# A change to a kernel

A Trainium2 kernel in raw Bass. Each change is traced through the code before it is run; then its result is given, and at the end why.

## The inputs

The reference program's inputs, by name, type and shape:

~~~text
x: float32 [64, 128, 128]
ctx_2048: float32 [64, 77, 256]
mask_S_fk1: float32 [128]
mask_S_fk0: float32 [128]
L0_xattn_wq: float32 [128, 128]
L0_xattn_wk: float32 [256, 32]
L0_xattn_wv: float32 [256, 32]
L0_xattn_wo: float32 [128, 128]
L0_xattn_norm_w: float32 [128]
L1_xattn_Wq: float32 [128, 1024]
L1_xattn_Wk: float32 [256, 1024]
L1_xattn_Wv: float32 [256, 1024]
L1_xattn_Wo: float32 [1024, 128]
L1_xattn_bo: float32 [128]
L1_xattn_token_indices_A: int32 [2]
L1_xattn_token_indices_B: int32 [2]
L2_xattn_wq: float32 [128, 128]
L2_xattn_wk: float32 [256, 32]
L2_xattn_wv: float32 [256, 32]
L2_xattn_wo: float32 [128, 128]
L2_xattn_norm_w: float32 [128]
L3_xattn_Wq: float32 [128, 1024]
L3_xattn_Wk: float32 [256, 1024]
L3_xattn_Wv: float32 [256, 1024]
L3_xattn_Wo: float32 [1024, 128]
L3_xattn_bo: float32 [128]
L3_xattn_token_indices_A: int32 [2]
L3_xattn_token_indices_B: int32 [2]
~~~

## The kernel

This version passes the check below. Parts that the changes do not touch are left out, as marked.

~~~python
from contextlib import ExitStack
import numpy as np
import concourse.bass as bass
from concourse import mybir
ALU = mybir.AluOpType
ACT = mybir.ActivationFunctionType
AX_X = mybir.AxisListType.X
F32 = mybir.dt.float32
F16 = mybir.dt.float16
BF16 = mybir.dt.bfloat16
I32 = mybir.dt.int32
P = 128
H = 16
# ... lines 14 to 22 left out
HI, LO = 0, 1
def build(nc, x_d, ctx_d, mask_a_d, mask_b_d, gqa_w, mha_w, out_d):
    B, T, D = x_d.shape
    S, C = ctx_d.shape[1:]
    KC = C // P
    GD = D // H
    KVG = gqa_w[0]["wk"].shape[1] // GD
    R = H // KVG
    INNER = mha_w[0]["Wq"].shape[1]
    MD = INNER // H
    NOC = INNER // P
    HPC = P // MD
    HS = H * S
    BANK = 512
# ... lines 37 to 39 left out
    W_GQA = 16.0
    W_M = 16.0
    W_V = 64.0
# ... lines 43 to 65 left out
    HEADS_O = 7
    O_PARTS = [(0, 2 * HEADS_O), (2 * HEADS_O, H)]
# ... lines 68 to 105 left out
        it, j = it + j // SLOTS, j % SLOTS
# ... lines 107 to 113 left out
    BLOCKS = -(-HS // P)
    G_BLOCKS = [(0, CUT // P), (CUT // P, BLOCKS)]
    BLOCK_HEADS = [(c * P // S, min(HS, (c + 1) * P) - 1) for c in range(BLOCKS)]
    BLOCK_HEADS = [(h0, last // S + 1) for h0, last in BLOCK_HEADS]
    PIECE = [sum(h1 - h0 for h0, h1 in BLOCK_HEADS[:c]) for c in range(BLOCKS + 1)]
    VGROUPS = KVG + max(h1 - h0 for h0, h1 in BLOCK_HEADS) - 1
    VW = GD + 1
# ... lines 121 to 123 left out
    def part(m):
# ... lines 125 to 151 left out
    RING = 3
# ... lines 153 to 157 left out
    def ring_before(it, n, use):
        order = [u for q in range(n - 3, n + 1) for u in ring_uses(q)]
        place = len(order) - len(ring_uses(n)) + ring_uses(n).index(use) - RING
# ... lines 161 to 180 left out
    with ExitStack() as ctx:
# ... lines 182 to 185 left out
        def sem(name):
            return ctx.enter_context(nc.semaphore(name))
# ... lines 188 to 191 left out
        wq_r = [sb(f"wq_r{n}", [P, 2, R, KVG, 4, GD], F16) for n in range(2)]
        wk_r = [sb(f"wk_r{n}", [P, 2, KC, KVG, 4, GD], F16) for n in range(2)]
        wv_g = [sb(f"wv_g{n}", [P, 2, KC, VGROUPS * GD], F16) for n in range(2)]
        wo_g = [sb(f"wo_g{n}", [P, 2, D], F16) for n in range(2)]
        m_w = [sb(f"m_w{n}", [P, 2, H, KC, D], F16) for n in range(2)]
        wv_m = [sb(f"wv_m{n}", [P, 2, KC, INNER], F16) for n in range(2)]
        wo_m = [sb(f"wo_m{n}", [P, 2, NOC, D], F16) for n in range(2)]
        norm_w = sb("norm_w", [P, 2], F32)
        bo = sb("bo", [P, 2], F32)
        taken = [0]
        def in_arena(width, dt):
            words = width if dt == F32 else (width + 1) // 2
            view = arena[:, taken[0]:taken[0] + words]
            taken[0] += words
            assert taken[0] <= ARENA
            return view if dt == F32 else view.bitcast(dt)[:, 0:width]
        st_wq = in_arena(INNER, F32)
        st_wk = in_arena(KC * INNER, F32).rearrange("p (k n) -> p k n", k=KC)
        st_wv = in_arena(KC * INNER, F32).rearrange("p (k n) -> p k n", k=KC)
        st_wo = in_arena(NOC * D, F32).rearrange("p (k n) -> p k n", k=NOC)
        wq_t = in_arena(NOC * D, F32).rearrange("p (a b) -> p a b", a=NOC)
        wk_t = in_arena(NOC * C, F32).rearrange("p (a b) -> p a b", a=NOC)
        st_gq = in_arena(2 * D, F32).rearrange("p (n d) -> p n d", n=2)
        st_go = in_arena(2 * D, F32).rearrange("p (n d) -> p n d", n=2)
        st_gk = in_arena(2 * KC * KVG * GD, F32).rearrange("p (n k d) -> p n k d", n=2, k=KC)
# ... lines 217 to 222 stand in the diff
        flat_f, head_f = in_arena(BLOCKS, F32), in_arena(H + 1, F32)
        from_head = in_arena(BLOCKS * (H + 1), F32).rearrange("p (c h) -> p c h", c=BLOCKS)
        in_head = in_arena(BLOCKS * H, F32).rearrange("p (c h) -> p c h", c=BLOCKS)
        taken[0] = 0
        p_tm = in_arena(2 * H * T, F16).rearrange("p (k a h t) -> p k a h t", k=2, a=2, t=T)
        p_tg = [in_arena(2 * (b1 - b0) * T, F16).rearrange("p (a b t) -> p a b t", a=2, t=T) for b0, b1 in G_BLOCKS]
        o_s = in_arena(2 * NOC * P, F16).rearrange("p (a n) -> p a n", a=2)
        o_t = in_arena(2 * NOC * T, F16).rearrange("p (a c t) -> p a c t", a=2, t=T)
        o_n = in_arena(NOC * P, F32)
        g_s = [in_arena(4 * HS, F16).rearrange("p (a t h s) -> p a t h s", a=2, t=2, s=S) for n in range(2)]
# ... lines 233 to 240 left out
        part_i = sb("part_i", [P, 1], I32)
# ... lines 242 to 246 left out
        key_i = sb("key_i", [P, S], I32)
        flat_i = sb("flat_i", [P, BLOCKS], I32)
        head_i = sb("head_i", [P, H + 1], I32)
        key_f = sb("key_f", [P, S], F32)
# ... lines 251 to 293 left out
        og_view = o_ps[:, 0, 0:H * VW]
        SS_COL = HS + 8
        om_main = o_ps[:, :, 0:HEADS_O * (MD + 1)].rearrange("p b (h d) -> p b h d", d=MD + 1)
        def om_rest(b):
            return ring[:, b, P:P + (H - 2 * HEADS_O) * (MD + 1)].rearrange("p (b h d) -> p b h d", b=1, d=MD + 1)
        V_COL = P
        X_IN, CT_IN = slice(0, T), slice(P, P + KC * S)
        sems = {name: sem(name) for name in PER_ITEM}
        load_x = [sem(f"load_x{n}") for n in range(STREAMS)]
        load_c = [sem(f"load_c{n}") for n in range(STREAMS)]
# ... lines 304 to 311 stand in the diff
        ident_ready = sem("ident_ready")
        split_gqa = sem("split_gqa")
        split_vo = sem("split_vo")
# ... lines 315 to 327 stand in the diff
            def load_mha(n):
                if n:
# ... lines 330 to 339 stand in the diff
                sp.dma_start(mask_r[row:row + 3, 0, :],
                             d.rearrange("(a t) -> a t", a=1).to_broadcast([3, T])).then_inc(load_small, 16)
                n_small += 1
            for n in range(2):
                for row, d in ((0, mha_w[n]["tok_a"]), (3, mha_w[n]["tok_b"])):
                    sp.dma_start(tok_i[row:row + 3, 2 * n, :],
                                 d.rearrange("(a t) -> a t", a=1).to_broadcast([3, 2])).then_inc(load_small, 16)
                sp.dma_start(tok_i[0:6, 2 * n + 1, :],
                             mha_w[n]["tok_b"].rearrange("(a t) -> a t", a=1).to_broadcast([6, 2])).then_inc(load_small, 16)
                sp.dma_start(norm_w[:, n:n + 1], gqa_w[n]["norm_w"].rearrange("(p a) -> p a", a=1)).then_inc(load_small, 16)
                sp.dma_start(bo[:, n:n + 1], mha_w[n]["bo"].rearrange("(p a) -> p a", a=1)).then_inc(load_small, 16)
                sp.dma_start(st_gq[:, n, :], gqa_w[n]["wq"]).then_inc(load_small, 16)
                sp.dma_start(st_gk[:, n, :, :], gqa_w[n]["wk"].rearrange("(k p) n -> p k n", p=P)).then_inc(load_small, 16)
                sp.dma_start(st_gv[:, n, :, :], gqa_w[n]["wv"].rearrange("(k p) n -> p k n", p=P)).then_inc(load_small, 16)
                sp.dma_start(st_go[:, n, :], gqa_w[n]["wo"]).then_inc(load_small, 16)
# ... lines 355 to 415 left out
            def pair(it, n):
# ... lines 417 to 434 left out
            for it in range(1, NIT):
                for n in range(PAIRS):
                    pair(it, n)
            for n in range(TAIL):
                pair(NIT, n)
            for st in range(STREAMS):
                sp.wait_ge(stored[st], 16 * (NIT + 1))
        @block.gpsimd
        def _(pool):
            pool.memset(ident[:, :], 0.0).then_inc(pool_step, 1)
# ... lines 445 to 457 stand in the diff
            pool.memset(p_sm[:, :, :, :, S:P].rearrange("p k a h s -> p (k a h) s"), 0.0).then_inc(consts_pool, 1)
            pool.memset(p_sg[1][:, :, HS - CUT:], 0.0).then_inc(consts_pool, 1)
            pool.memset(zeros[:, :], 0.0).then_inc(consts_pool, 1)
            pool.memset(picks[:, :], 0.0).then_inc(pool_step, 1)
            pool.memset(log_w[:, :], float(np.log(W_P))).then_inc(consts_pool, 1)
            for n in range(2):
                pool.memset(v_gqa[n][:, :, :, :], 0.0).then_inc(pool_step, 1)
                pool.memset(v_tile[n][:, :, :, :], 0.0).then_inc(pool_step, 1)
            pool.memset(v_fourth[:, :, :, :], 0.0).then_inc(consts_pool, 1)
            for n in range(STREAMS):
                pool.memset(y_out[n][:, n // 4 * (D // 2):(n // 4 + 1) * (D // 2)], 0.0).then_inc(stored[n], 16)
            pool.wait_ge(pool_step, 6)
            for n in range(2):
                pool.memset(v_gqa[n][0:S, :, HI, GD:VW], 1.0).then_inc(consts_pool, 1)
                pool.memset(v_tile[n][0:S + PART, HI, :, MD:MD + 1], 1.0).then_inc(consts_pool, 1)
            pool.wait_ge(ident_ready, 1)
            pool.tensor_scalar(ident_y[:, :], ident[:, :], 1.0 / Y_SCALE, None, ALU.mult).then_inc(consts_pool, 1)
# ... lines 475 to 480 stand in the diff
                if is_gqa(j):
                    sq = x_sq[j // 2 % 2]
                    pool.tensor_tensor(sq[:, :], x_f[st][:, :], x_f[st][:, :], ALU.mult).then_inc(sems["sq_f32"], 1)
                    pool.wait_ge(sems["sq_hi"], at("sq_hi", it, j, 1))
                    pool.wait_ge(sems["sq_f32"], at("sq_f32", it, j, 1))
                    pool.tensor_tensor(x_sp[st][:, LO, :], sq[:, :], x_sp[st][:, HI, :], ALU.subtract).then_inc(sems["sq"], 1)
                else:
                    n = layer(j) // 2
                    pool.tensor_tensor(x_b[st][:, :], x_f[st][:, :], bo[:, n:n + 1].to_broadcast([P, T]), ALU.add).then_inc(sems["xb"], 1)
                pool.tensor_copy(x_s[st][:, HI, :], x_f[st][:, :]).then_inc(sems[x + "hi"], 1)
                pool.wait_ge(sems[x + "hi"], at(x + "hi", it, j, 1))
                pool.tensor_tensor(x_s[st][:, LO, :], x_f[st][:, :], x_s[st][:, HI, :], ALU.subtract).then_inc(sems[x + "lo"], 1)
            def context_parts(it, g):
                c = ctx_four[stream(g) // 4]
                pool.wait_ge(sems["ct_lo"], at("ct_lo", it, g, 1))
                for n, (a, e) in enumerate(PART_OF):
                    piece = c[:, :, :, 3, a:e].rearrange("p a k s -> p (a k) s")
                    ins = pool.tensor_tensor(c[:, :, :, n, S:S + e - a].rearrange("p a k s -> p (a k) s"), piece,
                                             ones_h[:, :].unsqueeze(2).to_broadcast([P, 2 * KC, e - a]), ALU.mult)
                ins.then_inc(sems["ct_parts"], 1)
# ... lines 501 to 504 left out
            def low_part(it, j, k):
                if is_gqa(j):
                    a, e = G_COLS[k]
                    pool.wait_ge(sems["pg_hi"], at("pg_hi", it, j, k + 1))
                    pool.tensor_tensor(p_sg[k][:, LO, 0:e - a], probs_g[:, a:e], p_sg[k][:, HI, 0:e - a],
                                       ALU.subtract).then_inc(sems["pg_lo"], 1)
# ... lines 511 to 513 left out
                pool.tensor_tensor(p_sm[:, k, LO, :, 0:S], probs_m[:, hs, :], p_sm[:, k, HI, :, 0:S],
                                   ALU.subtract).then_inc(sems["pm_lo"], 1)
            def spread_keys(it, g):
# ... lines 517 to 520 left out
                pool.tensor_tensor(k_bd[:, :, :], k_mix[:, :].unsqueeze(1).to_broadcast(width),
                                   group_mask[:, :].unsqueeze(2).to_broadcast(width), ALU.mult).then_inc(sems["kb"], 1)
            def pack_values(it, g):
# ... lines 524 to 526 left out
                pool.tensor_tensor(v_packed[g // 2 % 2][:, :, :, :].rearrange("p n a d -> p n (a d)"), v_all[:, :, :],
                                   piece_mask[:, :].unsqueeze(2).to_broadcast([P, PIECE[-1], 2 * VW]), ALU.mult).then_inc(sems["vp"], 1)
            def low_turned(it, g):
                pool.wait_ge(sems["ot_copy"], at("ot_copy", it, g, 1))
                pool.tensor_tensor(o_tg[:, LO, :], o_tf[:, :], o_tg[:, HI, :], ALU.subtract).then_inc(sems["ot_lo"], 1)
            def low_out(it, m):
                pool.wait_ge(sems["o_hi"], at("o_hi", it, m, 1))
                pool.tensor_tensor(o_s[:, LO, :], o_n, o_s[:, HI, :], ALU.subtract).then_inc(sems["o_lo"], 1)
            def pair(it, n):
# ... lines 536 to 556 left out
                    low_part(it, m, 0)
                    low_part(it, m, 1)
            for n in range(-3, PAIRS):
                pair(0, n)
            for it in range(1, NIT):
                for n in range(PAIRS):
                    pair(it, n)
            for n in range(TAIL):
                pair(NIT, n)
        @block.scalar
        def _(act):
# ... lines 568 to 595 stand in the diff
                b = ring_bank(n, ("ct", g, 0))
                act.wait_ge(sems["ct_raw"], at("ct_raw", it, g, 1))
                high(x_f[stream(g)][:, :], ring[:, b, X_IN], 1.0).then_inc(sems["xg_f32"], 1)
            def normalise_rest(it, n, m):
                act.wait_ge(sems["om_rcp"], at("om_rcp", it, m, 2))
                act.wait_ge(sems["om_norm"], at("om_norm", it, m, 1))
                for h in range(*O_PARTS[1]):
                    ins = act.activation(o_n[:, h * MD:(h + 1) * MD], om_rest(ring_bank(n, ("ot", m - 1, 0)))[:, 0, h - O_PARTS[1][0], 0:MD],
                                         ACT.Copy, scale=den_r[:, H + h:H + h + 1])
                ins.then_inc(sems["om_norm"], 1)
            def squares(it, g):
# ... lines 607 to 609 left out
            def turn_context(it, n, g):
# ... lines 611 to 613 left out
                high(ctx_t[stream(g)][:, HI], ring[:, b, CT_IN].rearrange("p (k s) -> p k s", s=S), 1.0).then_inc(sems["ct_hi"], 1)
# ... lines 615 to 624 left out
            def picked_values(it, n, g):
# ... lines 626 to 629 left out
                high(v_all[:, :, :].rearrange("p n d -> p (n d)"), ring[:, b, 0:PIECE[-1] * 2 * VW], 1.0).then_inc(sems["vp_copy"], 1)
# ... lines 631 to 646 left out
            def queries(it, n, g):
# ... lines 648 to 651 left out
                high(q_hi[:, :, :], ring[:, b, :].rearrange("p (r t) -> p r t", t=T), 1.0).then_inc(sems["q_hi"], 1)
# ... lines 653 to 659 left out
            def high_g(it, g, k):
# ... lines 661 to 664 left out
                high(p_sg[k][:, HI, 0:e - a], probs_g[:, a:e], 1.0).then_inc(sems["pg_hi"], 1)
# ... lines 666 to 672 left out
            def high_m(it, m, k):
# ... lines 674 to 677 left out
                high(p_sm[:, k, HI, :, 0:S], probs_m[:, hs, :], 1.0).then_inc(sems["pm_hi"], 1)
            def high_out(it, m):
# ... lines 680 to 682 left out
                high(o_s[:, HI, :], o_n, 1.0).then_inc(sems["o_hi"], 1)
            def turned(it, n, g):
# ... lines 685 to 690 left out
                high(o_tg[:, HI, :], ring[:, b, 0:T], 1.0).then_inc(sems["ot_hi"], 1)
                high(o_tf[:, :], ring[:, b, 0:T], 1.0).then_inc(sems["ot_copy"], 1)
            def last_layer(it, n, m):
# ... lines 694 to 697 left out
                high(y_out[st][:, :], ring[:, b, 0:D], Y_SCALE).then_inc(sems["out"], 1)
            def pair(it, n):
# ... lines 700 to 748 left out
            for n in range(TAIL):
                pair(NIT, n)
        @block.vector
        def _(dve):
            def low(out, in_, scale, hi):
                return dve.scalar_tensor_tensor(out=out, in0=in_, scalar=scale, in1=hi, op0=ALU.mult, op1=ALU.subtract)
            def mixed(out, hi, minus_low_rows, raw):
                return dve.scalar_tensor_tensor(out=out, in0=hi, scalar=minus_low_rows, in1=raw, op0=ALU.mult, op1=ALU.add)
            steps = [0]
            def step(ins):
# ... lines 759 to 782 stand in the diff
                for n, (bits, keep) in enumerate(((shift, 1), (shift + 1, 1), (shift + 2, KVG - 1))):
                    step(dve.tensor_scalar(bits_i[:, n:n + 1], part_i[:, :], bits, keep, ALU.logical_shift_right, ALU.bitwise_and))
                step(dve.tensor_copy(bits_f[:, :], bits_i[:, :]))
# ... lines 786 to 791 stand in the diff
                    step(dve.tensor_tensor(row_sel[:, k:k + 1], row_sel[:, k:k + 1], row_sel[:, 4:5], ALU.add))
                step(dve.tensor_scalar(row_sel[:, 3:4], part_f[0:6, 0:1], 3.0, None, ALU.is_lt))
                tok_flat = tok_f[:, :, :].rearrange("p a b -> p (a b)")
                wrap_flat = tok_w[:, :, :].rearrange("p a b -> p (a b)")
                step(dve.tensor_copy(tok_flat, tok_i[:, :, :].rearrange("p a b -> p (a b)")))
                step(dve.tensor_scalar(wrap_flat, tok_flat, 0.0, float(S), ALU.is_lt, ALU.mult))
                step(dve.tensor_tensor(tok_flat, tok_flat, wrap_flat, ALU.add))
                for a in range(4):
                    for b in range(2):
                        step(dve.tensor_scalar(hit[:, a, b, :], key_f[0:6, :], tok_f[:, a, b:b + 1], None, ALU.is_equal))
                    step(dve.tensor_tensor(hit_any[:, a, :], hit[:, a, 0, :], hit[:, a, 1, :], ALU.max))
            def pieces():
                step(dve.tensor_copy(flat_f[:, :], flat_i[:, :]))
                step(dve.tensor_copy(head_f[:, :], head_i[:, :]))
                wide = [P, BLOCKS, H + 1]
                step(dve.tensor_tensor(from_head[:, :, :], flat_f[:, :].unsqueeze(2).to_broadcast(wide),
                                       head_f[:, :].unsqueeze(1).to_broadcast(wide), ALU.is_ge))
                step(dve.tensor_tensor(in_head[:, :, :], from_head[:, :, 0:H], from_head[:, :, 1:H + 1], ALU.subtract))
                for c, (h0, h1) in enumerate(BLOCK_HEADS):
                    dve.tensor_copy(piece_mask[:, PIECE[c]:PIECE[c + 1]], in_head[:, c, h0:h1]).then_inc(dve_step, 1)
                    steps[0] += 1
                dve.wait_ge(dve_step, steps[0])
            def bias_factors():
# ... lines 815 to 823 left out
                step(dve.tensor_copy(mask_p[:, 0, :], m[2]))
                step(dve.tensor_tensor(m[3], m[2], mask_p[:, 0, :], ALU.subtract))
                step(dve.tensor_copy(mask_p[:, 1, :], m[3]))
                step(dve.tensor_tensor(m[4], m[3], mask_p[:, 1, :], ALU.subtract))
                step(dve.tensor_copy(mask_p[:, 2, :], m[4]))
                step(dve.tensor_scalar(m[5], mask_p[:, 0, :], row_sel[:, 0:1], None, ALU.mult))
                step(dve.scalar_tensor_tensor(out=m[6], in0=mask_p[:, 1, :], scalar=row_sel[:, 1:2], in1=m[5], op0=ALU.mult, op1=ALU.add))
                step(dve.scalar_tensor_tensor(out=bias_l[0:6, :], in0=mask_p[:, 2, :], scalar=row_sel[:, 2:3], in1=m[6], op0=ALU.mult, op1=ALU.add))
                for k in range(1, 3):
                    step(dve.tensor_copy(bias_l[32 * k:32 * k + 6, :], bias_l[0:6, :]))
# ... lines 834 to 842 stand in the diff
                        dve.tensor_copy(wq_r[n][:, LO, r], gq_s[:, n, LO].rearrange("p (g r a d) -> p r g a d", g=KVG, r=R, a=1)[:, r].to_broadcast([P, KVG, 4, GD])).then_inc(dve_ready, 1)
                    for kc in range(KC):
                        dve.tensor_copy(wk_r[n][:, LO, kc], gk_s[:, n, LO, kc].rearrange("p (g a d) -> p g a d", g=KVG, a=1).to_broadcast([P, KVG, 4, GD])).then_inc(dve_ready, 1)
# ... lines 846 to 867 stand in the diff
                low(ctx_t[st][:, LO], ring[:, b, CT_IN].rearrange("p (k s) -> p k s", s=S), 1.0, ctx_t[st][:, HI]).then_inc(sems["ct_lo"], 1)
            def keys_values(it, n, g):
                v, b = v_gqa[g // 2 % 2], ring_bank(n, ("kv", g, 0))
                dve.wait_ge(sems["kv_hi"], at("kv_hi", it, g, 1))
                if exists(it, g - 2):
                    dve.wait_ge(sems["kb"], at("kb", it, g - 2, 1))
                mixed(k_mix[:, :], k_hi[:, :], minus_low[:, 0:1], ring[:, b, 0:S])
                low(v[0:S, :, LO, 0:GD], ring[0:S, b, V_COL:V_COL + VGROUPS * GD].rearrange("p (g d) -> p g d", d=GD), 1.0,
                    v[0:S, :, HI, 0:GD]).then_inc(sems["kv_lo"], 1)
            def queries(it, n, g):
# ... lines 878 to 880 left out
            def folded(it, n, m, k):
# ... lines 882 to 884 left out
                dve.tensor_tensor(both[LO], ring[:, b, 0:(h1 - h0) * 2 * S].rearrange("p (h t s) -> p h t s", t=2, s=S),
                                  both[HI], ALU.subtract).then_inc(sems["g_lo"], 1)
            def values(it, n, m, k):
# ... lines 888 to 890 left out
                low(v[0:r, LO, hs, 0:MD], ring[0:r, b, :].rearrange("p (h d) -> p h d", d=MD), 1.0, v[0:r, HI, hs, 0:MD]).then_inc(sems["v_lo"], 1)
            def maximum_g(it, g):
                r = g // 2 % 2
                dve.wait_ge(sems["sg_raw"], at("sg_raw", it, g, 1))
                dve.tensor_scalar(ms[:, r:r + 1], sc_flat[:, SS_COL:SS_COL + 1], SS_MUL, SS_ADD, ALU.mult, ALU.add).then_inc(sems["ms"], 1)
# ... lines 896 to 900 left out
            def shift(out, hs, done):
                dve.tensor_tensor(out, s_view[:, hs, :], row_max[:, hs].unsqueeze(2).to_broadcast([P, hs.stop - hs.start, S]),
                                  ALU.subtract).then_inc(done, 1)
            def shift_g(it, g):
# ... lines 905 to 907 left out
                shift(shifted_g.rearrange("p (h s) -> p h s", s=S), slice(0, H), sems["sg_sub"])
# ... lines 909 to 914 left out
            def normalise_g(it, g):
# ... lines 916 to 918 left out
                dst = o_ng[:, :].rearrange("p (g r d) -> p r g d", r=R, d=GD)
                if exists(it, g - 2):
                    dve.wait_ge(sems["ot_raw"], at("ot_raw", it, g - 2, 1))
                dve.reciprocal(r, o[:, :, :, GD:VW]).then_inc(sems["og_rcp"], 1)
                dve.wait_ge(sems["og_rcp"], at("og_rcp", it, g, 1))
                dve.tensor_tensor(dst, o[:, :, :, 0:GD], r.to_broadcast([P, R, KVG, GD]), ALU.mult).then_inc(sems["og_norm"], 1)
            def normalise_m(it, n, m, k):
# ... lines 926 to 931 left out
                dst = o_n[:, h0 * MD:h1 * MD].rearrange("p (b h d) -> p b h d", h=nh, d=MD)
# ... lines 933 to 936 left out
                dve.reciprocal(r, o[:, :, :, MD:MD + 1]).then_inc(sems["om_rcp"], 1)
# ... lines 938 to 940 left out
                dve.tensor_tensor(dst, o[:, :, :, 0:MD], r.to_broadcast([P, nb, nh, MD]), ALU.mult).then_inc(sems["om_norm"], 1)
            def finish_g(it, n, g):
                st, b = stream(g), ring_bank(n, ("yg", g, 0))
                dve.wait_ge(sems["yg_raw"], at("yg_raw", it, g, 1))
                dve.scalar_tensor_tensor(out=x_f[st][:, :], in0=ring[:, b, 0:T], scalar=Y_SCALE, in1=x_f[st][:, :],
                                         op0=ALU.mult, op1=ALU.add).then_inc(sems["xm_f32"], 1)
            def finish_m(it, n, m):
# ... lines 948 to 950 left out
                dve.scalar_tensor_tensor(out=x_f[st][:, :], in0=ring[:, b, 0:T], scalar=Y_SCALE, in1=x_b[st][:, :],
                                         op0=ALU.mult, op1=ALU.add).then_inc(sems["xg_f32"], 1)
            def pair(it, n):
# ... lines 954 to 995 left out
            for it in range(1, NIT):
                for n in range(PAIRS):
                    pair(it, n)
            for n in range(TAIL):
                pair(NIT, n)
        @block.tensor
        def _(pe):
            def split_product(out, terms):
                passes = [(a[x], b[y]) for a, b in terms for x, y in ((HI, HI), (HI, LO), (LO, HI))]
                for n, (a, b) in enumerate(passes):
                    ins = pe.matmul(out, a, b, start=(n == 0), stop=(n == len(passes) - 1))
# ... lines 1007 to 1040 stand in the diff
                if free:
                    pe.wait_ge(sems[free[0]], free[1])
                return ring_bank(n, use)
            def turn_inputs(it, n, g):
                st, b = stream(g), bank_for(it, n, ("ct", g, 0))
                pe.wait_ge(load_x[st], 16 * (round_of(it, g) + 1))
                pe.transpose(ring[:, b, X_IN], x_nat[st][:, :], ident[:, :]).then_inc(sems["x_in"], 1)
                pe.wait_ge(load_c[st], 16 * (round_of(it, g) + 1))
                for kc in range(KC):
                    ins = pe.transpose(ring[:, b, P + kc * S:P + (kc + 1) * S], ctx_nat[st][:, kc * P:(kc + 1) * P], ident[0:S, 0:S])
                ins.then_inc(sems["ct_raw"], 1)
            def keys_values(it, n, g):
# ... lines 1053 to 1058 left out
                split_product(ring[0:S, b, V_COL:V_COL + VGROUPS * GD],
                              [(hl(lambda i: ct[:, i, kc, :]), hl(lambda i: wv_g[w][:, i, kc, :])) for kc in range(KC)]).then_inc(sems["kv_raw"], 1)
            def pick_values(it, n, g):
                b = bank_for(it, n, ("vp", g, 0))
                pe.wait_ge(sems["kv_lo"], at("kv_lo", it, g, 1))
                for c, (h0, h1) in enumerate(BLOCK_HEADS):
                    first = h0 % KVG
                    ins = pe.matmul(ring[:, b, PIECE[c] * 2 * VW:PIECE[c + 1] * 2 * VW], picks[:, c * P:(c + 1) * P],
                                    v_gqa[g // 2 % 2][:, first:first + h1 - h0].rearrange("p n a d -> p (n a d)"), start=True, stop=True)
                ins.then_inc(sems["vp_raw"], 1)
            def queries(it, n, g):
                st, w, b = stream(g), layer(g) // 2, bank_for(it, n, ("q", g, 0))
                pe.wait_ge(sems["xg_lo"], at("xg_lo", it, g, 1))
                for r in range(R):
                    ins = split_product(ring[:, b, r * T:(r + 1) * T],
                                        [(hl(lambda i: wq_r[w][:, i, r].rearrange("p g a d -> p (g a d)")), hl(lambda i: x_s[st][:, i, :]))])
                ins.then_inc(sems["q_raw"], 1)
            def folded(it, n, m, k):
                two = slice(stream(m) % 4, stream(m) % 4 + 2)
                ct, w, b, (h0, h1) = ctx_four[stream(m) // 4], layer(m) // 2, bank_for(it, n, ("g", m, k)), G_CHUNKS[k]
                for h in range(h0, h1):
                    ins = split_product(ring[:, b, (h - h0) * 2 * S:(h - h0 + 1) * 2 * S].rearrange("p (t s) -> p t s", t=2),
                                        [(hl(lambda i: m_w[w][:, i, m_place(h), kc, :]),
                                          hl(lambda i: ct[:, i, kc, two, 0:S])) for kc in range(KC)])
                ins.then_inc(sems["g_raw"], 1)
            def context_values(it, n, m, k):
# ... lines 1085 to 1088 left out
                split_product(ring[0:r, b, :],
                              [(hl(lambda i: ct[:, i, kc, 0:r]), hl(lambda i: wv_m[w][:, i, kc, n0:n1])) for kc in range(KC)]).then_inc(sems["v_raw"], 1)
# ... lines 1091 to 1095 left out
            def scores_g(it, g):
# ... lines 1097 to 1104 left out
                for r in range(R):
                    a = r * GS
                    while a < (r + 1) * GS:
                        e = min((r + 1) * GS, (a // BANK + 1) * BANK)
                        ins = pe.matmul(sc_flat[:, a:e], q_mix[:, r, :], kb[:, a - r * GS:e - r * GS], start=True, stop=True)
                        a = e
                ins.then_inc(sems["sg_raw"], 1)
            def scores_m(it, m, k):
# ... lines 1113 to 1125 left out
                for x, y in ((HI, HI), (HI, LO), (LO, HI)):
                    ins = pe.matmul(sc_flat[:, a:e], x_s[st][:, x, :], g[:, y, a:e], start=False, stop=(x == LO))
                ins.then_inc(sems["sm_raw"], 1)
            def values_g(it, g):
# ... lines 1130 to 1134 left out
                for k, (b0, b1) in enumerate(G_BLOCKS):
# ... lines 1136 to 1138 left out
                    for c in range(b0, b1):
                        h0, h1 = BLOCK_HEADS[c]
                        for x, y in ((HI, HI), (HI, LO), (LO, HI)):
                            ins = pe.matmul(og_view[:, h0 * VW:h1 * VW], p_tg[k][:, x, c - b0, :],
                                            v_packed[g // 2 % 2][:, PIECE[c]:PIECE[c + 1], y, :],
                                            start=False, stop=(c == BLOCKS - 1 and x == LO))
                ins.then_inc(sems["og_raw"], 1)
            def values_m(it, m):
# ... lines 1147 to 1154 left out
                for k in range(2):
                    pe.wait_ge(sems[f"turned_m{k}"], at(f"turned_m{k}", it, m, 16))
                    for h in range(k * HALF, min((k + 1) * HALF, O_PARTS[0][1])):
                        b, place = divmod(h, HEADS_O)
                        ins = split_product(om_main[:, b, place, :],
                                            [(hl(lambda i: p_tm[:, k, i, h - k * HALF, :]), hl(lambda i: v_mha[tile_of(m)][:, i, h, :]))])
                ins.then_inc(sems["om_raw"], 1)
            def rest_and_turn(it, n, g):
                m, b = g + 1, bank_for(it, n, ("ot", g, 0))
                if exists(it, m):
                    for h in range(*O_PARTS[1]):
                        ins = split_product(om_rest(b)[:, 0, h - O_PARTS[1][0], :],
                                            [(hl(lambda i: p_tm[:, 1, i, h - HALF, :]), hl(lambda i: v_mha[tile_of(m)][:, i, h, :]))])
                    ins.then_inc(sems["om_raw"], 1)
# ... lines 1169 to 1171 left out
            def output_g(it, n, g):
                w, b = layer(g) // 2, bank_for(it, n, ("yg", g, 0))
                pe.wait_ge(sems["ot_lo"], at("ot_lo", it, g, 1))
                split_product(ring[:, b, 0:T], [(hl(lambda i: wo_g[w][:, i, :]), hl(lambda i: o_tg[:, i, :]))]).then_inc(sems["yg_raw"], 1)
            def output_m(it, n, m):
# ... lines 1177 to 1185 left out
                for i, (o, a) in enumerate(passes):
                    ins = pe.matmul(ring[:, b, 0:D], o, a, start=False, stop=(i == len(passes) - 1))
                ins.then_inc(sems["ym_raw"], 1)
            def pair(it, n):
# ... lines 1190 to 1221 left out
                    if exists(it, j):
                        context_values(it, n, j, k)
                if exists(it, m - 2):
                    values_m(it, m - 2)
                for j, k in value_chunks(n)[1:2]:
                    if exists(it, j):
                        context_values(it, n, j, k)
            for n in range(-3, PAIRS):
                pair(0, n)
            for it in range(1, NIT):
                for n in range(PAIRS):
# ... lines 1233 to 1242 stand in the diff
def kernel(**inputs):
    import numpy as _np
    import concourse.bacc as _bacc
    from concourse import mybir as _mybir
    from concourse.bass_utils import run_bass_kernel_spmd as _run
    nc = _bacc.Bacc("TRN2", target_bir_lowering=False, num_devices=1)
    arrays = {}
    def given(name):
        a = _np.ascontiguousarray(inputs[name])
        arrays[f"in_{name}_dram"] = a
# ... lines 1253 to 1261 left out
~~~

## The check

Each version is built for the chip and then run in the instruction-level simulator with its race detector on. The run must end, and the outputs must be finite and agree with the reference within bounds. A version can fail by a data race, a semaphore race, a deadlock, NaN or inf, wrong values, a read of memory that it has not written, or a refusal by the build. The simulator fills memory that was never written with NaN and refuses most reads of bytes that still belong to an earlier tile. The race detector takes semaphore waits and drains, with what follows from them, as order. Queue order serves between TensorE's matmuls and transposes, except in the row-tile case below; on another engine it does not order a compute instruction's write after an earlier compute instruction's read, whatever the distance. It also counts as data races, when nothing orders them, two engines on one PSUM bank and 32-partition quadrant, reads included; two matmuls from different row tiles of one tiling mode into one bank and quadrant; and two Pool instructions in which different Q7 cores both read or both write the same 16 partitions, the cores being counted from each operand's start partition. A wait on an engine's compute instruction covers its earlier compute instructions. Most reads of SBUF or PSUM bytes last written under another tensor's name are refused, padding included.

## Change 1, to the kernel above

~~~diff
--- before.py
+++ after.py
@@ -217,6 +217,9 @@
         st_gv = in_arena(2 * KC * KVG * GD, F32).rearrange("p (n k d) -> p n k d", n=2, k=KC)
         gq_s = in_arena(4 * D, F16).rearrange("p (n a d) -> p n a d", n=2, a=2)
         gk_s = in_arena(4 * KC * KVG * GD, F16).rearrange("p (n a k d) -> p n a k d", n=2, a=2, k=KC)
+        st_wv1 = in_arena(KC * INNER, F32).rearrange("p (k n) -> p k n", k=KC)
+        st_wo1 = in_arena(NOC * D, F32).rearrange("p (k n) -> p k n", k=NOC)
+        st_v, st_o = [st_wv, st_wv1], [st_wo, st_wo1]
         mask_r = in_arena(8 * P, F32)[0:6].rearrange("p (n t) -> p n t", n=8)
         hit = in_arena(8 * S, F32)[0:6].rearrange("p (n b s) -> p n b s", n=4, b=2)
         hit_any = in_arena(4 * S, F32)[0:6].rearrange("p (n s) -> p n s", n=4)
@@ -304,8 +307,8 @@
         stored = [sem(f"stored{n}") for n in range(STREAMS)]
         load_small = sem("load_small")
         load_qk = sem("load_qk")
-        load_vo = sem("load_vo")
-        vo_free = sem("vo_free")
+        load_vo = [sem(f"load_vo{n}") for n in range(2)]
+        vo_split = sem("vo_split")
         consts_pool = sem("consts_pool")
         pool_step = sem("pool_step")
         dve_step = sem("dve_step")
@@ -315,13 +318,19 @@
         dve_ready = sem("dve_ready")
         prep_raw = sem("prep_raw")
         prep_hi = sem("prep_hi")
-        prep_free = sem("prep_free")
+        turned_first = sem("turned_first")
+        turned_second = sem("turned_second")
+        fold_free = sem("fold_free")
+        scaled_q = sem("scaled_q")
+        wide_gqa = sem("wide_gqa")
+        counted = sem("counted")
         prep_banks = [t[:, n, :] for t, size in ((ring, RING), (o_ps, 2), (sc, 3)) for n in range(size)]
         NB = len(prep_banks)
         NTQ = NOC // 4
         NTK = NOC * KC // 4
         NMM = H * KC // 4
         PREP = NTQ + NTK + NMM
+        FOLD_ORDER = [c for pair in zip(range(NMM // 2), range(NMM // 2, NMM)) for c in pair]
         block = ctx.enter_context(nc.Block())
         @block.sync
         def _(sp):
@@ -330,10 +339,8 @@
                     sp.wait_ge(prep_raw, NTQ + NTK)
                 sp.dma_start(st_wq, mha_w[n]["Wq"]).then_inc(load_qk, 16)
                 sp.dma_start(st_wk, mha_w[n]["Wk"].rearrange("(k p) n -> p k n", p=P)).then_inc(load_qk, 16)
-                if n:
-                    sp.wait_ge(vo_free, 2)
-                sp.dma_start(st_wv, mha_w[n]["Wv"].rearrange("(k p) n -> p k n", p=P)).then_inc(load_vo, 16)
-                sp.dma_start(st_wo, mha_w[n]["Wo"].rearrange("(k p) n -> p k n", p=P)).then_inc(load_vo, 16)
+                sp.dma_start(st_v[n], mha_w[n]["Wv"].rearrange("(k p) n -> p k n", p=P)).then_inc(load_vo[n], 16)
+                sp.dma_start(st_o[n], mha_w[n]["Wo"].rearrange("(k p) n -> p k n", p=P)).then_inc(load_vo[n], 16)
             load_mha(0)
             n_small = 0
             for row, d in ((0, mask_a_d), (3, mask_b_d)):
@@ -445,13 +452,13 @@
             pool.wait_ge(pool_step, 1)
             pool.affine_select(out=ident[:, :], in_=ident[:, :], compare_op=ALU.not_equal, fill=1.0, base=0,
                                pattern=[[-1, P]], channel_multiplier=1).then_inc(ident_ready, 1)
+            pool.iota(part_i[:, :], pattern=[[0, 1]], base=0, channel_multiplier=1).then_inc(counted, 1)
+            pool.iota(key_i[:, :], pattern=[[1, S]], base=0, channel_multiplier=0).then_inc(counted, 1)
+            pool.iota(flat_i[:, :], pattern=[[P, BLOCKS]], base=0, channel_multiplier=1).then_inc(counted, 1)
+            pool.iota(head_i[:, :], pattern=[[S, H + 1]], base=0, channel_multiplier=0).then_inc(counted, 1)
             pool.memset(ones[:, :], 1.0).then_inc(consts_pool, 1)
             pool.memset(ones_h[:, :], 1.0).then_inc(consts_pool, 1)
             pool.memset(minus_half[:, :], -0.5).then_inc(consts_pool, 1)
-            pool.iota(part_i[:, :], pattern=[[0, 1]], base=0, channel_multiplier=1).then_inc(consts_pool, 1)
-            pool.iota(key_i[:, :], pattern=[[1, S]], base=0, channel_multiplier=0).then_inc(consts_pool, 1)
-            pool.iota(flat_i[:, :], pattern=[[P, BLOCKS]], base=0, channel_multiplier=1).then_inc(consts_pool, 1)
-            pool.iota(head_i[:, :], pattern=[[S, H + 1]], base=0, channel_multiplier=0).then_inc(consts_pool, 1)
             pool.memset(bias_l[:, :], 0.0).then_inc(consts_pool, 1)
             for n in range(2):
                 pool.memset(bias_r[n][:, :, :], 0.0).then_inc(consts_pool, 1)
@@ -475,6 +482,30 @@
             pool.tensor_copy(picks[0:S, 0:HS].rearrange("p (h s) -> p h s", s=S),
                              ident[0:S, 0:S].unsqueeze(1).to_broadcast([S, H, S])).then_inc(consts_pool, 1)
             pool.wait_ge(load_small, 16 * SMALL_LOADS)
+            def spread_weights():
+                pool.wait_ge(scaled_q, 2)
+                for n in range(2):
+                    pool.tensor_scalar(gq_s[:, n, HI], st_gq[:, n, :], W_GQA, None, ALU.mult).then_inc(split_gqa, 1)
+                    pool.tensor_scalar(gk_s[:, n, HI], st_gk[:, n], W_GQA, None, ALU.mult).then_inc(split_gqa, 1)
+                    pool.tensor_scalar(wo_g[n][:, HI], st_go[:, n, :], W_V, None, ALU.mult).then_inc(split_gqa, 1)
+                    pool.tensor_scalar(wv_g[n][:, HI, :, 0:KVG * GD], st_gv[:, n, :, :], W_V, None, ALU.mult).then_inc(split_gqa, 1)
+                    pool.tensor_scalar(wv_g[n][:, HI, :, KVG * GD:], st_gv[:, n, :, 0:(VGROUPS - KVG) * GD], W_V, None, ALU.mult).then_inc(split_gqa, 1)
+                for n in range(2):
+                    for r in range(R):
+                        pool.tensor_scalar(wq_r[n][:, HI, r], st_gq[:, n, :].rearrange("p (g r a d) -> p r g a d", g=KVG, r=R, a=1)[:, r].to_broadcast([P, KVG, 4, GD]),
+                                           W_GQA, None, ALU.mult).then_inc(wide_gqa, 1)
+                    for kc in range(KC):
+                        pool.tensor_scalar(wk_r[n][:, HI, kc], st_gk[:, n, kc, :].rearrange("p (g a d) -> p g a d", g=KVG, a=1).to_broadcast([P, KVG, 4, GD]),
+                                           W_GQA, None, ALU.mult).then_inc(wide_gqa, 1)
+            def low_first_out():
+                pool.wait_ge(split_vo, 2)
+                pool.tensor_scalar(st_wv, st_wv, W_V, None, ALU.mult).then_inc(pool_step, 1)
+                pool.tensor_scalar(st_wo, st_wo, W_V, None, ALU.mult).then_inc(pool_step, 1)
+                pool.wait_ge(pool_step, 8)
+                pool.tensor_tensor(wv_m[0][:, LO], st_wv, wv_m[0][:, HI], ALU.subtract).then_inc(vo_split, 1)
+                pool.tensor_tensor(wo_m[0][:, LO], st_wo, wo_m[0][:, HI], ALU.subtract).then_inc(vo_split, 1)
+            spread_weights()
+            low_first_out()
             def x_parts(it, j):
                 st, x = stream(j), "xg_" if is_gqa(j) else "xm_"
                 pool.wait_ge(sems[x + "f32"], at(x + "f32", it, j, 1))
@@ -568,28 +599,24 @@
             def high(out, in_, scale):
                 return act.activation(out, in_, ACT.Copy, scale=scale)
             def split_out(n):
-                act.wait_ge(load_vo, 32 * (n + 1))
-                high(wv_m[n][:, HI], st_wv, W_V).then_inc(split_vo, 1)
-                high(wo_m[n][:, HI], st_wo, W_V).then_inc(split_vo, 1)
+                act.wait_ge(load_vo[n], 32)
+                high(wv_m[n][:, HI], st_v[n], W_V).then_inc(split_vo, 1)
+                high(wo_m[n][:, HI], st_o[n], W_V).then_inc(split_vo, 1)
             def fold_high(n):
-                for c in range(NMM):
-                    k = n * PREP + NTQ + NTK + c
+                for i, c in enumerate(FOLD_ORDER):
+                    k = n * PREP + NTQ + NTK + i
+                    act.wait_ge(prep_raw, k + 1 + (i + 1) % 2)
+                    high(m_w[n][:, HI].rearrange("p h k c -> p (h k c)")[:, c * BANK:(c + 1) * BANK], prep_banks[k % NB], W_M).then_inc(prep_hi, 1)
+            def turned_weights():
+                for c in range(NTQ + NTK):
+                    k = PREP + c
                     act.wait_ge(prep_raw, k + 1)
-                    high(m_w[n][:, HI].rearrange("p h k c -> p (h k c)")[:, c * BANK:(c + 1) * BANK], prep_banks[k % NB], W_M).then_inc(prep_hi, 1)
+                    dst = (wq_t if c < NTQ else wk_t).rearrange("p a b -> p (a b)")
+                    o = (c if c < NTQ else c - NTQ) * BANK
+                    high(dst[:, o:o + BANK], prep_banks[k % NB], 1.0).then_inc(turned_second, 1)
             split_out(0)
             fold_high(0)
-            act.wait_ge(load_small, 16 * SMALL_LOADS)
-            act.wait_ge(dve_ready, 1)
-            for n in range(2):
-                high(gq_s[:, n, HI], st_gq[:, n, :], W_GQA).then_inc(split_gqa, 1)
-                high(gk_s[:, n, HI], st_gk[:, n], W_GQA).then_inc(split_gqa, 1)
-                for r in range(R):
-                    high(wq_r[n][:, HI, r], st_gq[:, n, :].rearrange("p (g r a d) -> p r g a d", g=KVG, r=R, a=1)[:, r].to_broadcast([P, KVG, 4, GD]), W_GQA).then_inc(split_gqa, 1)
-                for kc in range(KC):
-                    high(wk_r[n][:, HI, kc], st_gk[:, n, kc, :].rearrange("p (g a d) -> p g a d", g=KVG, a=1).to_broadcast([P, KVG, 4, GD]), W_GQA).then_inc(split_gqa, 1)
-                high(wv_g[n][:, HI, :, 0:KVG * GD], st_gv[:, n, :, :], W_V).then_inc(split_gqa, 1)
-                high(wv_g[n][:, HI, :, KVG * GD:], st_gv[:, n, :, 0:(VGROUPS - KVG) * GD], W_V).then_inc(split_gqa, 1)
-                high(wo_g[n][:, HI], st_go[:, n, :], W_V).then_inc(split_gqa, 1)
+            turned_weights()
             split_out(1)
             fold_high(1)
             def first_x(it, n, g):
@@ -759,24 +786,23 @@
                 steps[0] += 1
                 ins.then_inc(dve_step, 1)
                 dve.wait_ge(dve_step, steps[0])
-            def turned_weights(n):
+            def turned_weights():
                 for c in range(NTQ + NTK):
-                    k = n * PREP + c
-                    dve.wait_ge(prep_raw, k + 1)
+                    dve.wait_ge(prep_raw, c + 1)
                     dst = (wq_t if c < NTQ else wk_t).rearrange("p a b -> p (a b)")
                     o = (c if c < NTQ else c - NTQ) * BANK
-                    dve.tensor_copy(dst[:, o:o + BANK], prep_banks[k % NB]).then_inc(prep_free, 1)
+                    dve.tensor_copy(dst[:, o:o + BANK], prep_banks[c % NB]).then_inc(turned_first, 1)
             def fold_low(n):
-                for c in range(NMM):
-                    k = n * PREP + NTQ + NTK + c
-                    dve.wait_ge(prep_hi, n * NMM + c + 1)
+                for i, c in enumerate(FOLD_ORDER):
+                    k = n * PREP + NTQ + NTK + i
+                    dve.wait_ge(prep_hi, n * NMM + i + 1)
                     part = slice(c * BANK, (c + 1) * BANK)
                     low(m_w[n][:, LO].rearrange("p h k c -> p (h k c)")[:, part], prep_banks[k % NB], W_M,
-                        m_w[n][:, HI].rearrange("p h k c -> p (h k c)")[:, part]).then_inc(prep_free, 1)
-            def split_out(n):
-                dve.wait_ge(split_vo, 2 * (n + 1))
-                low(wv_m[n][:, LO], st_wv, W_V, wv_m[n][:, HI]).then_inc(vo_free, 1)
-                low(wo_m[n][:, LO], st_wo, W_V, wo_m[n][:, HI]).then_inc(vo_free, 1)
+                        m_w[n][:, HI].rearrange("p h k c -> p (h k c)")[:, part]).then_inc(fold_free, 1)
+            def split_out():
+                dve.wait_ge(split_vo, 4)
+                low(wv_m[1][:, LO], st_wv1, W_V, wv_m[1][:, HI]).then_inc(vo_split, 1)
+                low(wo_m[1][:, LO], st_wo1, W_V, wo_m[1][:, HI]).then_inc(vo_split, 1)
             def selectors():
                 step(dve.tensor_copy(part_f[:, 0:1], part_i[:, :]))
                 shift = int(np.log2(GD))
@@ -786,6 +812,7 @@
                 step(dve.tensor_scalar(minus_low[:, :], bits_f[:, 0:2], -1.0, None, ALU.mult))
                 for g in range(KVG):
                     step(dve.tensor_scalar(group_mask[:, g:g + 1], bits_f[:, 2:3], float(g), None, ALU.is_equal))
+            def mask_rows():
                 for k in range(3):
                     step(dve.tensor_scalar(row_sel[:, k:k + 1], part_f[0:6, 0:1], float(k), None, ALU.is_equal))
                     step(dve.tensor_scalar(row_sel[:, 4:5], part_f[0:6, 0:1], float(k + 3), None, ALU.is_equal))
@@ -834,9 +861,8 @@
                     for n in range(2):
                         step(dve.tensor_copy(bias_r[n][32 * k:32 * k + 6, :, :], bias_r[n][0:6, :, :]))
             def split_gqa_weights():
-                NSPLIT = 5 + R + KC
                 for n in range(2):
-                    dve.wait_ge(split_gqa, NSPLIT * (n + 1))
+                    dve.wait_ge(split_gqa, 5 * (n + 1))
                     step(low(gq_s[:, n, LO], st_gq[:, n, :], W_GQA, gq_s[:, n, HI]))
                     step(low(gk_s[:, n, LO], st_gk[:, n], W_GQA, gk_s[:, n, HI]))
                     for r in range(R):
@@ -846,22 +872,23 @@
                     low(wo_g[n][:, LO], st_go[:, n, :], W_V, wo_g[n][:, HI]).then_inc(dve_ready, 1)
                     low(wv_g[n][:, LO, :, 0:KVG * GD], st_gv[:, n, :, :], W_V, wv_g[n][:, HI, :, 0:KVG * GD]).then_inc(dve_ready, 1)
                     low(wv_g[n][:, LO, :, KVG * GD:], st_gv[:, n, :, 0:(VGROUPS - KVG) * GD], W_V, wv_g[n][:, HI, :, KVG * GD:]).then_inc(dve_ready, 1)
-            turned_weights(0)
-            dve.wait_ge(consts_pool, CONSTS)
+            turned_weights()
+            dve.wait_ge(counted, 4)
+            selectors()
+            pieces()
             dve.wait_ge(load_small, 16 * SMALL_LOADS)
             for n in range(2):
-                step(dve.tensor_scalar(st_gq[:, n, :], st_gq[:, n, :], norm_w[:, n:n + 1], None, ALU.mult))
-            dve.tensor_copy(key_f[:, :], key_i[:, :]).then_inc(dve_ready, 1)
-            split_out(0)
-            selectors()
-            pieces()
+                dve.tensor_scalar(st_gq[:, n, :], st_gq[:, n, :], norm_w[:, n:n + 1], None, ALU.mult).then_inc(scaled_q, 1)
             fold_low(0)
-            turned_weights(1)
+            step(dve.tensor_copy(key_f[:, :], key_i[:, :]))
+            mask_rows()
+            dve.wait_ge(scaled_q, 2)
+            split_gqa_weights()
+            dve.wait_ge(consts_pool, CONSTS)
             bias_factors()
-            split_gqa_weights()
+            split_out()
+            fold_low(1)
             assert steps[0] == DVE_STEPS, steps[0]
-            split_out(1)
-            fold_low(1)
             def turn_context(it, n, g):
                 st, b = stream(g), ring_bank(n, ("ct", g, 0))
                 dve.wait_ge(sems["ct_hi"], at("ct_hi", it, g, 1))
@@ -1007,34 +1034,44 @@
                 return ins
             def hl(f):
                 return f(HI), f(LO)
-            pe.wait_ge(ident_ready, 1)
-            for n in range(2):
+            def turn_weights(n):
                 pe.wait_ge(load_qk, 32 * (n + 1))
                 k = n * PREP
                 blocks = [(st_wq[:, c * P:(c + 1) * P]) for c in range(NOC)]
                 blocks += [(st_wk[:, kc, c * P:(c + 1) * P]) for c in range(NOC) for kc in range(KC)]
                 for q in range(0, len(blocks), 4):
-                    if k >= NB:
-                        pe.wait_ge(prep_free, k - NB + 1)
+                    if n:
+                        pe.wait_ge(fold_free, k - NB - NTQ - NTK + 1)
                     for m in range(4):
                         ins = pe.transpose(prep_banks[k % NB][:, m * P:(m + 1) * P], blocks[q + m], ident[:, :])
                     ins.then_inc(prep_raw, 1)
                     k += 1
-                pe.wait_ge(prep_free, n * PREP + NTQ + NTK)
-                for q in range(0, H * KC, 4):
-                    if k >= NB:
-                        pe.wait_ge(prep_free, k - NB + 1)
+            def fold_weights(n):
+                pe.wait_ge(turned_second if n else turned_first, NTQ + NTK)
+                if n:
+                    pe.wait_ge(fold_free, NMM)
+                k = n * PREP + NTQ + NTK
+                for i in range(0, NMM, 2):
                     for m in range(4):
-                        place, kc = divmod(q + m, KC)
-                        r, pair = place // NOC * MD, place % NOC
-                        ins = pe.matmul(prep_banks[k % NB][:, m * P:(m + 1) * P], wk_t[r:r + MD, pair, kc * P:(kc + 1) * P],
-                                        wq_t[r:r + MD, pair, :], start=True, stop=True)
-                    ins.then_inc(prep_raw, 1)
-                    k += 1
-            pe.wait_ge(prep_free, 2 * PREP)
-            pe.wait_ge(vo_free, 4)
+                        for t in range(2):
+                            place, kc = divmod(FOLD_ORDER[i + t] * 4 + m, KC)
+                            r, pair = place // NOC * MD, place % NOC
+                            ins = pe.matmul(prep_banks[(k + t) % NB][:, m * P:(m + 1) * P], wk_t[r:r + MD, pair, kc * P:(kc + 1) * P],
+                                            wq_t[r:r + MD, pair, :], start=True, stop=True)
+                            if m == 3:
+                                ins.then_inc(prep_raw, 1)
+                    k += 2
+            pe.wait_ge(ident_ready, 1)
+            turn_weights(0)
+            fold_weights(0)
+            turn_weights(1)
+            fold_weights(1)
+            pe.wait_ge(fold_free, 2 * NMM)
+            pe.wait_ge(vo_split, 4)
             pe.wait_ge(consts_pool, CONSTS)
-            pe.wait_ge(dve_ready, 1 + 2 * (R + KC + 3))
+            pe.wait_ge(counted, 4)
+            pe.wait_ge(wide_gqa, 2 * (R + KC))
+            pe.wait_ge(dve_ready, 2 * (R + KC + 3))
             pe.wait_ge(dve_step, DVE_STEPS)
             def bank_for(it, n, use):
                 free = ring_free(it, n, use)
@@ -1233,10 +1270,10 @@
                     pair(it, n)
             for n in range(TAIL):
                 pair(NIT, n)
-CONSTS = 21
+CONSTS = 17
 ARENA = 16256
 SMALL_LOADS = 20
-DVE_STEPS = 79
+DVE_STEPS = 78
 _GQA = ("wq", "wk", "wv", "wo", "norm_w")
 _MHA = {"Wq": "Wq", "Wk": "Wk", "Wv": "Wv", "Wo": "Wo", "bo": "bo",
         "tok_a": "token_indices_A", "tok_b": "token_indices_B"}
~~~

### Trace

1. Hunks in order.
- Arena: `st_wv1`, `st_wo1` inserted before `mask_r`; lists `st_v`, `st_o`.
- Semaphores: `load_vo` becomes two; `vo_free` becomes `vo_split`; `prep_free` splits into `turned_first`, `turned_second`, `fold_free`; new `scaled_q`, `wide_gqa`, `counted`; `FOLD_ORDER`.
- SP: second Wv/Wo go to their own buffers, with no wait on `vo_free`.
- Pool: iotas move earlier onto `counted`; `spread_weights` and `low_first_out` are added.
- ACT: fold in `FOLD_ORDER`, second turned copies; GQA splits removed.
- DVE: first turned copies, `mask_rows` split off, reordered prologue, `split_out` for n=1 only.
- PE: `turn_weights`, `fold_weights` with two interleaved chunks.
- `CONSTS` 21 to 17, `DVE_STEPS` 79 to 78.

2. Shapes. `x_in` transposes and `norm_w` give D = T = 128, so GD = 8; `KVG*4*GD` filling 128 gives KVG = 4, R = 4. `HEADS_O = 7` in a 512 bank with MD+1 columns fits MD = 64, so INNER = 1024, NOC = 8. The lines that hand `ctx_d` to `build` are left out. S = 77 fits: the printed main overlay is 2048+1280+1024+1024+1024+4928 = 11328 words, and four HS-wide fp32 areas would make exactly 16256. KC = 2 is taken.

3. Does the arena still fit? In words: 1024+2048+2048+1024+1024+2048 = 9216; `st_gq`, `st_go` 512; `st_gk`, `st_gv` 256; `gq_s` 256; `gk_s` 128, giving 10368. New 2048+1024 gives 13440. `mask_r` 1024, `hit` 616, `hit_any` 308, then 10+17+170+160 = 15745. That is 62980 bytes against 65024, under `assert taken[0] <= ARENA`. KC = 3 would exceed it, so a passing build needs KC of 2 or less.

4. Prep counts: NTQ = 2, NTK = 4, NMM = 8, PREP = 14, NB = 8. `FOLD_ORDER` = 0,4,1,5,2,6,3,7.

5. PSUM reuse, since the fold loop has no wait inside. n=0: transposes k=0..5 fill banks 0..5 without waits, first use. Folds k=6..13 use banks 6,7,0..5; `pe.wait_ge(turned_first, 6)` precedes them, so DVE has read banks 0..5. n=1: k=14 (bank 6) waits `fold_free` 14-8-6+1 = 1, the release of fold i=0 in bank 6; k=19 (bank 3) waits 6, fold i=5, k=11, bank 3. Folds k=20..27 use banks 4,5,6,7,0..3 after `turned_second` 6 and `fold_free` 8. No bank comes twice in one fold pass, as NMM equals NB. All reuse is covered.

6. Row tiles. Chunk c covers places 2c and 2c+1. Chunks 0..3 have place 0..7, r=0; chunks 4..7 have place 8..15, r=64. So each pair runs two row tiles concurrently. Do they meet in a bank? t=0 goes to k%8 and t=1 to (k+1)%8, k = 6,8,10,12 and 20,22,24,26: r=0 always on even banks, r=64 on odd. Within a bank, all four m share one row tile. The Trainium skill's PSUM page makes different row tiles in one bank and quadrant a collision; banks differ here.

7. Does a reader start while the other half of the pair can still be unfinished? ACT waits `k + 1 + (i + 1) % 2`: i=0, k=6 waits 8; i=1, k=7 waits 8; i=7, k=13 waits 14. Both final matmuls are covered each time. The tensor-engine page says matmuls complete in program order, so the count is unambiguous. DVE waits `prep_hi` i+1, which follows ACT's read of the same bank. The data slice uses c, the bank uses i, consistently in both engines and PE.

8. `wq_t` and `wk_t` written again by ACT. The last readers are PE's n=0 folds. ACT waits `prep_raw` 15 for c=0, an increment after all fourteen n=0 ones, and DVE's first writes were awaited by PE through `turned_first`. Both hazards are ordered.

9. SP: the second Wq/Wk load waits `prep_raw` 6, all n=0 transposes. `st_v[1]` is fresh space, so losing `vo_free` costs nothing. `load_vo[n]` has exactly two DMAs, and 32 means both are full.

10. Pool `spread_weights`. It reads `st_gq` after `scaled_q` 2, both DVE in-place scalings; `st_gk`, `st_gv`, `st_go` after `load_small`. The splits count 5 per n, matching `5 * (n + 1)`; HI and `wq_r` HI come from the same engine and factor, so LO copied from `gq_s` fits them. Operands are SBUF, three free dims or fewer, starting at partition 0, so no Q7 core crosses another's partitions. `wide_gqa` 2*(4+2) = 12 matches PE's wait.

11. `low_first_out`. In-place scaling overwrites `st_wv`, `st_wo`, which ACT reads: `split_vo` 2 covers both reads and the HI writes. `pool_step` before: ident 1, picks 1, four memsets, 6; plus two is 8, the awaited total. The subtraction gives W_V·w − HI as before. `vo_split` ends at 2 from Pool plus 2 from DVE, and only 4 is awaited, so no partial count matters.

12. DVE without the `consts_pool` wait in front. `selectors` and `pieces` read `part_i`, `flat_i`, `head_i`, covered by `counted` 4; no printed Pool memset touches their outputs. `mask_rows` reads `part_f` (stepped), `tok_i` (`load_small`) and `key_f` (stepped). `bias_factors`, which uses `bias_l` and `bias_r`, comes after `CONSTS`. Its left-out lines 815 to 823 cannot be checked.

13. Constants. Four iotas leave `consts_pool`: 17. Steps lose two scalings and gain `key_f`: 78. `dve_ready` loses the `key_f` increment, and PE's wait drops the 1.

14. Deadlock? Pool reaches `counted` and `ident_ready` unaided. DVE turned needs PE transposes only; `scaled_q` follows `load_small`. `fold_low(0)` needs ACT `split_out(0)`, whose load SP issued first. DVE then waits on Pool's `split_gqa`, which needs only `scaled_q`. `split_out` waits `split_vo` 4; ACT reaches it after `turned_weights`, needing PE n=1 transposes, which need `fold_free` up to 6, already given. `fold_low(1)` is last on DVE, and ACT's `fold_high(1)` needs nothing later from DVE. No cycle.

15. Main-loop overlay writes onto staging space. Pool's reads end by `vo_split` and `wide_gqa`, DVE's by `dve_ready`, `dve_step`, `vo_split`; ACT's staging reads are covered through `split_vo` into `vo_split`. PE holds for all of them, and the printed overlay producers follow PE results. Lines 233 to 240 are left out.

16. Weighing. Nothing printed is left open. The riskiest access is the interleaved row-tile matmul into `prep_banks[(k + t) % NB]`; separate bank parity plus `fold_free` NMM and ACT's pair wait close it. The residue is KC, S and hidden lines. The forecast is that it will pass.

Verdict before the run: it passes the check (chance of passing: 84 in 100).

### Result

The version passed the check. It also gave the right result on a Trainium2 chip.

## Why change 1 passed

A near version failed with a semaphore race:

~~~text
SemaphoreRace: SP (I-79) increments semaphore 192:load_vo from 32 to 48 and is not ordered after Activation (I-9942)'s wait for it >= 32, which can be met by SP (I-54) (incremented it to 16), SP (I-55) (incremented it to 32) and also by SP (I-55) (incremented it to 32) and this update: on hardware the wait may pass after either.
~~~

From that version to this one:

~~~diff
--- before.py
+++ after.py
@@ -308,5 +308,5 @@
         load_small = sem("load_small")
         load_qk = sem("load_qk")
-        load_vo = sem("load_vo")
+        load_vo = [sem(f"load_vo{n}") for n in range(2)]
         vo_split = sem("vo_split")
         consts_pool = sem("consts_pool")
@@ -340,6 +340,6 @@
                 sp.dma_start(st_wq, mha_w[n]["Wq"]).then_inc(load_qk, 16)
                 sp.dma_start(st_wk, mha_w[n]["Wk"].rearrange("(k p) n -> p k n", p=P)).then_inc(load_qk, 16)
-                sp.dma_start(st_v[n], mha_w[n]["Wv"].rearrange("(k p) n -> p k n", p=P)).then_inc(load_vo, 16)
-                sp.dma_start(st_o[n], mha_w[n]["Wo"].rearrange("(k p) n -> p k n", p=P)).then_inc(load_vo, 16)
+                sp.dma_start(st_v[n], mha_w[n]["Wv"].rearrange("(k p) n -> p k n", p=P)).then_inc(load_vo[n], 16)
+                sp.dma_start(st_o[n], mha_w[n]["Wo"].rearrange("(k p) n -> p k n", p=P)).then_inc(load_vo[n], 16)
             load_mha(0)
             n_small = 0
@@ -600,5 +600,5 @@
                 return act.activation(out, in_, ACT.Copy, scale=scale)
             def split_out(n):
-                act.wait_ge(load_vo, 32 * (n + 1))
+                act.wait_ge(load_vo[n], 32)
                 high(wv_m[n][:, HI], st_v[n], W_V).then_inc(split_vo, 1)
                 high(wo_m[n][:, HI], st_o[n], W_V).then_inc(split_vo, 1)
~~~

The change drops `sp.wait_ge(vo_free, 2)`, so SP can issue the second `Wv` and `Wo` loads before ACT has passed its first wait. SP's remaining wait, `sp.wait_ge(prep_raw, NTQ + NTK)`, shows only that PE transposed the Wq and Wk blocks. PE does not wait for `load_vo`, so that wait says nothing about ACT.

With one `load_vo`, ACT's wait for 32 could be met by the two first-round loads (16, then 32) or with help from the second round. The message names this: SP I-79 raises `load_vo` from 32 to 48, unordered after Activation I-9942's wait for it >= 32. The deciding rule is the message's: a later update that can also meet a wait must be ordered after it, or after the increments that the wait counted; here it is ordered after neither. The DMA page of the Trainium skill gives the chip side: increments of DMAs in flight that share a semaphore can fill a count before the awaited data has landed.

In this version `load_vo[n]` receives exactly the two loads of round n and `act.wait_ge(load_vo[n], 32)` takes their full total, so nothing later can meet it. In the starting kernel the shared semaphore was protected by `sp.wait_ge(vo_free, 2)`: those increments came from DVE after `split_vo`, which ACT raised only after its wait. `load_qk` stays shared safely, because SP's `prep_raw` wait follows PE's `load_qk` wait.

The trace in hindsight. The forecast was right. Step 9 decided it: it noted that `load_vo[n]` has exactly two DMAs and that 32 means both are full, which is what the near version lacked. Step 9 did not spell out that a shared counter would have raced, and step 16 ranked the row-tile matmuls as the riskiest access instead.

The recounts agree: 15745 arena words, bank reuse at k = 14 to 27, ACT waits of 8, 8 and 14, `pool_step` 8, `wide_gqa` 12, `CONSTS` 17, `DVE_STEPS` 78.

Step 2 guessed S and KC, step 12 left `bias_factors` partly unseen, and step 15 leaned on left-out overlay lines. The pass settles those doubts for the check.

To carry over. When a change removes the wait that kept a second round of DMA loads behind the first round's consumer, check the semaphore as well as the buffer: give each round its own semaphore, or find another wait that orders the later increments after the earlier wait or after the increments it counts.
